# Phase 1 to phase 2 hand-over of the two-phase LRPE block kernel: scratch layout, output-bias load, and early start of the KV transposes and first mixing steps

A Trainium2 kernel in raw Bass, reviewed for correctness before it was run.

## The reference

~~~python
import numpy as np
import jax
import jax.numpy as jnp
def _softmax(x, axis=-1):
    return jax.nn.softmax(x, axis=axis)
def _gelu(x):
    return jax.nn.gelu(x, approximate=True)
def _silu(x):
    return jax.nn.silu(x)
def _sigmoid(x):
    return jax.nn.sigmoid(x)
def _layernorm(x, axis=-1, eps=1e-05):
    m = jnp.mean(x, axis=axis, keepdims=True)
    v = jnp.var(x, axis=axis, keepdims=True)
    return (x - m) / jnp.sqrt(v + eps)
def _scatter_add(tgt, idx, src, axis=0):
    return tgt.at[idx].add(src)
def _segment_sum(src, seg, n):
    return jax.ops.segment_sum(src, seg, n)
kernel_name = 'mk_prb_d1_jaxref_r4_26b9dd'
def setup_inputs(seed: int=0):
    np.random.seed(seed)
    _w = jnp.asarray
    def _L0_attn_setup():
        import jax, jax.numpy as jnp
        import numpy as np
        B, N, D, H = (2, 512, 256, 16)
        DH = D // H
        EPS = 1e-05
        def _lrpe(t, theta, n):
            idx = jnp.arange(n, dtype=t.dtype).reshape(1, n, 1)
            th = theta * idx
            return jnp.concatenate([t * jnp.cos(th), t * jnp.sin(th)], axis=-1)
        key = jax.random.key(seed)
        ks = jax.random.split(key, 8)
        x = jax.random.normal(ks[0], (B, N, D), dtype=jnp.float32)
        context = jax.random.normal(ks[1], (B, N, D), dtype=jnp.float32)
        Wqkvu = jax.random.normal(ks[2], (4 * D, D), dtype=jnp.float32) * 0.02
        bqkvu = jax.random.normal(ks[3], (4 * D,), dtype=jnp.float32) * 0.02
        Wout = jax.random.normal(ks[4], (D, D), dtype=jnp.float32) * 0.02
        bout = jax.random.normal(ks[5], (D,), dtype=jnp.float32) * 0.02
        theta = (10000.0 ** (-2.0 / D * jnp.arange(D, dtype=jnp.float32))).reshape(H, 1, DH)
        ln_w = jnp.ones((D,), dtype=jnp.float32)
        ln_b = jnp.zeros((D,), dtype=jnp.float32)
        return {'x': x, 'context': context, 'Wqkvu': Wqkvu, 'bqkvu': bqkvu, 'Wout': Wout, 'bout': bout, 'theta': theta, 'ln_w': ln_w, 'ln_b': ln_b}
    _L0_attn_in = _L0_attn_setup()
    def _L0_ffn_setup():
        import jax, jax.numpy as jnp
        import numpy as np
        DIM = 256
        def _reference_tuple_inner(x, W_r, W_k, W_v, mu_r, mu_k):
            B, T, C = x.shape
            x_prev = jnp.concatenate([jnp.zeros((B, 1, C), x.dtype), x[:, :-1, :]], axis=1)
            xr = mu_r * x + (1.0 - mu_r) * x_prev
            xk = mu_k * x + (1.0 - mu_k) * x_prev
            r = jax.nn.sigmoid(jnp.einsum('btc,dc->btd', xr, W_r))
            k = jnp.einsum('btc,dc->btd', xk, W_k)
            k_act = jnp.square(jax.nn.relu(k))
            out = r * jnp.einsum('btc,dc->btd', k_act, W_v)
            new_state = x[:, -1, :]
            return (out, new_state)
        key = jax.random.key(seed)
        ks = jax.random.split(key, 6)
        B, T, C = (8, 512, DIM)
        x = jax.random.normal(ks[0], (B, T, C), dtype=jnp.float32)
        s = 1.0 / np.sqrt(C)
        W_r = jax.random.uniform(ks[1], (C, C), jnp.float32, -s, s)
        W_k = jax.random.uniform(ks[2], (C, C), jnp.float32, -s, s)
        W_v = jax.random.uniform(ks[3], (C, C), jnp.float32, -s, s)
        mu_r = jax.random.uniform(ks[4], (C,), jnp.float32)
        mu_k = jax.random.uniform(ks[5], (C,), jnp.float32)
        return {'x': x, 'W_r': W_r, 'W_k': W_k, 'W_v': W_v, 'mu_r': mu_r, 'mu_k': mu_k}
    _L0_ffn_in = _L0_ffn_setup()
    _d = {'L0_attn_x': _L0_attn_in['x'], 'L0_attn_context': _L0_attn_in['context'], 'L0_attn_Wqkvu': _L0_attn_in['Wqkvu'], 'L0_attn_bqkvu': _L0_attn_in['bqkvu'], 'L0_attn_Wout': _L0_attn_in['Wout'], 'L0_attn_bout': _L0_attn_in['bout'], 'L0_attn_theta': _L0_attn_in['theta'], 'L0_attn_ln_w': _L0_attn_in['ln_w'], 'L0_attn_ln_b': _L0_attn_in['ln_b'], 'L0_ffn_W_r': _L0_ffn_in['W_r'], 'L0_ffn_W_k': _L0_ffn_in['W_k'], 'L0_ffn_W_v': _L0_ffn_in['W_v'], 'L0_ffn_mu_r': _L0_ffn_in['mu_r'], 'L0_ffn_mu_k': _L0_ffn_in['mu_k']}
    _x0 = _d['L0_attn_x']
    _d['L0_attn_x'] = jax.random.normal(jax.random.fold_in(jax.random.key(seed), 1), (2, 2048, 256), dtype=_x0.dtype)
    del _x0
    return _d
def reference(L0_attn_x, L0_attn_context, L0_attn_Wqkvu, L0_attn_bqkvu, L0_attn_Wout, L0_attn_bout, L0_attn_theta, L0_attn_ln_w, L0_attn_ln_b, L0_ffn_W_r, L0_ffn_W_k, L0_ffn_W_v, L0_ffn_mu_r, L0_ffn_mu_k):
    def _L0_attn_ref(x, context, Wqkvu, bqkvu, Wout, bout, theta, ln_w, ln_b):
        import jax, jax.numpy as jnp
        import numpy as np
        B, N, D, H = (2, 512, 256, 16)
        DH = D // H
        EPS = 1e-05
        def _lrpe(t, theta, n):
            idx = jnp.arange(n, dtype=t.dtype).reshape(1, n, 1)
            th = theta * idx
            return jnp.concatenate([t * jnp.cos(th), t * jnp.sin(th)], axis=-1)
        b, n, d = x.shape
        qkvu = x @ Wqkvu.T + bqkvu
        q, k, v, u = jnp.split(qkvu, 4, axis=-1)
        tohead = lambda t: t.reshape(b, n, H, DH).transpose(0, 2, 1, 3)
        q, k, v = (tohead(q), tohead(k), tohead(v))
        q = jax.nn.silu(q)
        k = jax.nn.silu(k)
        q = _lrpe(q, theta, n)
        k = _lrpe(k, theta, n)
        qk = jnp.einsum('bhmd,bhnd->bhmn', q, k)
        out = jnp.einsum('bhmn,bhne->bhme', qk, v)
        out = out.transpose(0, 2, 1, 3).reshape(b, n, d)
        mu = jnp.mean(out, axis=-1, keepdims=True)
        var = jnp.var(out, axis=-1, keepdims=True)
        out = (out - mu) * jax.lax.rsqrt(var + EPS) * ln_w + ln_b
        out = u * out
        return out @ Wout.T + bout
    def _L0_ffn_ref(x, W_r, W_k, W_v, mu_r, mu_k):
        import jax, jax.numpy as jnp
        import numpy as np
        DIM = 256
        def _reference_tuple_inner(x, W_r, W_k, W_v, mu_r, mu_k):
            B, T, C = x.shape
            x_prev = jnp.concatenate([jnp.zeros((B, 1, C), x.dtype), x[:, :-1, :]], axis=1)
            xr = mu_r * x + (1.0 - mu_r) * x_prev
            xk = mu_k * x + (1.0 - mu_k) * x_prev
            r = jax.nn.sigmoid(jnp.einsum('btc,dc->btd', xr, W_r))
            k = jnp.einsum('btc,dc->btd', xk, W_k)
            k_act = jnp.square(jax.nn.relu(k))
            out = r * jnp.einsum('btc,dc->btd', k_act, W_v)
            new_state = x[:, -1, :]
            return (out, new_state)
        return _reference_tuple_inner(x, W_r, W_k, W_v, mu_r, mu_k)[0]
    x = L0_attn_x
    xn = _layernorm(x, axis=-1)
    x = x + _L0_attn_ref(xn, L0_attn_context, L0_attn_Wqkvu, L0_attn_bqkvu, L0_attn_Wout, L0_attn_bout, L0_attn_theta, L0_attn_ln_w, L0_attn_ln_b) + _L0_ffn_ref(xn, L0_ffn_W_r, L0_ffn_W_k, L0_ffn_W_v, L0_ffn_mu_r, L0_ffn_mu_k)
    return x
_drawn_inputs = setup_inputs
def setup_inputs(seed=0):
    import zlib
    import numpy as np
    out = dict(_drawn_inputs(seed))
    spreads = {'L0_attn_ln_w': (1.0, 0.6), 'L0_attn_ln_b': (0.0, 0.754)}
    factors = {'L0_attn_bqkvu': 2.781, 'L0_attn_bout': 2.728, 'L0_ffn_W_r': 3.186, 'L0_ffn_mu_r': 6.408}
    for name, (base, spread) in spreads.items():
        noise = np.random.default_rng([zlib.crc32(name.encode()), seed]).standard_normal(out[name].shape)
        drawn = base * np.exp(spread * noise) if base else spread * noise
        out[name] = jnp.asarray(drawn.astype(out[name].dtype))
    for name, factor in factors.items():
        out[name] = (out[name] * factor).astype(out[name].dtype)
    return out
~~~

## The kernel before

This version passed the check below.

Parts that the change does not touch are left out, as marked.

~~~python
from contextlib import ExitStack
import concourse.bass as bass
import numpy as np
from concourse import mybir
F32 = mybir.dt.float32
F32R = mybir.dt.float32r
U32 = mybir.dt.uint32
ALU = mybir.AluOpType
ACT = mybir.ActivationFunctionType
P = 128
EPS = 1e-5
TWO_PI_HI = 6.28125
TWO_PI_LO = float(np.float32(2 * np.pi - 6.28125))
INV_TWO_PI = float(np.float32(1 / (2 * np.pi)))
ROUND = float(1.5 * 2**23)
PI_BELOW = 3.1415925
def lrpe_block_kernel(nc, x, w_qkvu_t, b_qkvu, w_out_t, b_out, theta, ln_w, ln_b,
                      w_r_t, w_k_t, w_v_t, mu_r, mu_k, consts, out):
    B, N, D = x.shape
    C = D // P
    BLK = 512
    T = BLK // P
    NP = N // BLK
    NT = N // P
    G = 64
    SMALL_LOADS = 8
    assert B == 2 and D == 2 * P and T == 4
    x_v = x.rearrange("b (p t i) c -> b p i t c", t=T, i=P)
    out_v = out.rearrange("b (p t i) c -> b p i t c", t=T, i=P)
    with ExitStack() as ctx:
        def sb(name, shape, dt=F32, stack=None):
            return (stack or ctx).enter_context(nc.sbuf_tensor(name, shape, dt))
        def sem(name):
            return ctx.enter_context(nc.semaphore(name))
        xn_t = sb("xn_t", [P, C, B, 1 + N])
        q_t = sb("q_t", [P, C, B, N])
        rot_t = sb("rot_t", [P, 2, C, N])
        mix_hi = sb("mix_hi", [P, 4, C, D], F32R)
        mix_lo = sb("mix_lo", [P, 4, C, D], F32R)
        const = sb("const", [P, P + G + NT])
        cols = sb("cols", [P, 6 * C])
        neg_half = sb("neg_half", [P, T])
        neg_one = sb("neg_one", [P, T])
        eps = sb("eps", [P, T])
        half_pi = sb("half_pi", [P, 1])
        tick = sb("tick", [P, 1])
        stats = sb("stats", [P, T, 6])
        mv = sb("mv", [P, 2, T, 2])
        rstd = sb("rstd", [P, 2, T])
        nmr = sb("nmr", [P, 2, T])
        ident, mask, pos = const[:, 0:P], const[:, P:P + G], const[:, P + G:P + G + NT]
        bq, bu, lnw, lnb, mur, muk = (cols[:, C * i:C * i + C] for i in range(6))
        one = ExitStack()
# ... lines 54 to 56 left out
        w_lo = sb("w_lo", [P, C, 4 * D], F32R, stack=one)
        xn_hi = sb("xn_hi", [P, B, C, BLK], F32R, stack=one)
        xn_lo = sb("xn_lo", [P, B, C, BLK], F32R, stack=one)
        x_in = sb("x_in", [P, B, T, D], stack=one)
        rot = sb("rot", [P, 2, T, D], stack=one)
        k_silu = sb("k_silu", [P, T, D], stack=one)
        k_rot = sb("k_rot", [P, T, 2, D], stack=one)
        v_sb = sb("v_sb", [P, T, D], stack=one)
        u_out = sb("u_out", [P, B, C, BLK], stack=one)
        theta_bc = sb("theta_bc", [P, D], stack=one)
        b_v_bc = sb("b_v_bc", [P, D], stack=one)
        b_row = sb("b_row", [P, D], F32R, stack=one)
        ones_r = sb("ones_r", [P, P], F32R, stack=one)
        kv_acc = sb("kv_acc", [P, B, C, 2, G], stack=one)
        one.close()
        w_raw = w_stage[:].rearrange("p (c n) -> p c n", c=C)
        mix_raw = w_stage[:].rearrange("p (w c n) -> p w c n", w=4, c=C)
        b_raw = q_t[0:1, 0, 0, 0:D]
        two = ExitStack()
        kv_bd = sb("kv_bd", [P, B, 2, C, P], stack=two)
        q_rot = sb("q_rot", [P, 2, C, BLK], stack=two)
        diff = sb("diff", [P, C, BLK], stack=two)
        x_mix = sb("x_mix", [P, C, BLK], stack=two)
        xk_hi = sb("xk_hi", [P, C, BLK], F32R, stack=two)
        xk_lo = sb("xk_lo", [P, C, BLK], F32R, stack=two)
        xr_hi = sb("xr_hi", [P, C, BLK], F32R, stack=two)
        xr_lo = sb("xr_lo", [P, C, BLK], F32R, stack=two)
        k_relu = sb("k_relu", [P, BLK], stack=two)
        k_sq = sb("k_sq", [P, BLK], stack=two)
        ka_hi = sb("ka_hi", [P, C, BLK], F32R, stack=two)
        ka_lo = sb("ka_lo", [P, C, BLK], F32R, stack=two)
        z = sb("z", [P, T, D], stack=two)
        z_aff = sb("z_aff", [P, C, BLK], stack=two)
        u_in = sb("u_in", [P, C, BLK], stack=two)
        gated = sb("gated", [P, C, BLK], stack=two)
        g_hi = sb("g_hi", [P, C, BLK], F32R, stack=two)
        g_lo = sb("g_lo", [P, C, BLK], F32R, stack=two)
        r_tanh = sb("r_tanh", [P, T, D], stack=two)
        y = sb("y", [P, B, T, D], stack=two)
        x_res = sb("x_res", [P, B, T, D], stack=two)
        b_out_bc = sb("b_out_bc", [P, D], stack=two)
        two.close()
        u_dram = nc.dram_tensor("u_dram", [B, C, P, N], F32, kind="Internal").ap()
        bank = [ctx.enter_context(nc.psum_tensor(f"bank{i}", [P, BLK], F32)) for i in range(4)]
        pair_a = ctx.enter_context(nc.psum_tensor("pair_a", [P, 2, BLK], F32))
        pair_b = ctx.enter_context(nc.psum_tensor("pair_b", [P, 2, BLK], F32))
        k_ps, v_ps, rot_ps, kv_ps = bank
        xn_ps, qu_ps = pair_a, pair_b
        o_ps, z_ps = pair_a, pair_b
        kf_ps = bank[0]
        vf_ps = bank[1], bank[2]
        r_ps = bank[2], z_ps[:, 0]
        w_ps = bank[3], z_ps[:, 1]
        x_loaded = [sem(f"x_loaded{b}") for b in range(B)]
        w_loaded = [sem("w_kv_loaded"), sem("w_qu_loaded")]
# ... lines 112 to 158 left out
        block = ctx.enter_context(nc.Block())
        def turns(eng, body):
            body(0, False)
            with eng.Fori(1, NP - 1) as p:
# ... lines 163 to 178 left out
        def _(sp):
            sp.dma_start(x_in[:, 0], x_v[0, 0]).then_inc(x_loaded[0], 16)
            w_v = w_qkvu_t.rearrange("(c p) n -> p c n", p=P)
            sp.dma_start(w_raw[:, :, 0:2 * D], w_v[:, :, 0:2 * D]).then_inc(w_loaded[0], 16)
            sp.dma_start(x_in[:, 1], x_v[1, 0]).then_inc(x_loaded[1], 16)
            sp.dma_start(w_raw[:, :, 2 * D:], w_v[:, :, 2 * D:]).then_inc(w_loaded[1], 16)
            sp.wait_ge(w_hi_ready, 2)
            sp.wait_ge(w_lo_ready, 2)
            for i, w in enumerate((w_r_t, w_k_t, w_v_t, w_out_t)):
                sp.dma_start(mix_raw[:, i], w.rearrange("(c p) n -> p c n", p=P)).then_inc(mix_loaded, 16)
            def phase1(p, last):
                for b in range(B):
                    u = unit(p, b)
                    if not last:
                        sp.wait_ge(xn_transposed, u + 1)
                        sp.dma_start(x_in[:, b], x_v[b, bass.ds(p + 1, 1)].rearrange("o i t c -> i (o t) c")
                                     ).then_inc(x_loaded[b], 16)
                    sp.wait_ge(u_ready, 2 * u + 2)
                    sp.dma_start(u_dram[b, :, :, tokens(p)].rearrange("c p n -> p c n"), u_out[:, b]
                                 ).then_inc(u_spilled[b], 16)
            turns(sp, phase1)
            for b in range(B):
                sp.wait_ge(u_spilled[b], 16 * NP)
            sp.wait_ge(kv_turned, B)
            sp.dma_start(b_out_bc[:], b_out.to_broadcast([P, D])).then_inc(bout_loaded, 16)
            def store(p, b, u):
                sp.wait_ge(y_ready, 2 * u + 2)
                sp.dma_start(out_v[b, bass.ds(p, 1)].rearrange("o i t c -> i (o t) c"), y[:, b]
                             ).then_inc(stored[b], 16)
            def phase2(p, last):
                for b in range(B):
                    u = unit(p, b)
                    wait_for(sp, y_part, 2 * (u - 1))
                    sp.dma_start(x_res[:, b], x_v[b, bass.ds(p, 1)].rearrange("o i t c -> i (o t) c")
                                 ).then_inc(res_loaded[b], 16)
                    wait_for(sp, gated_ready, 2 * u)
                    sp.dma_start(u_in[:], u_dram[b, :, :, tokens(p)].rearrange("c p n -> p c n")
                                 ).then_inc(u_loaded, 16)
                    if has_before(p, b):
                        store(*unit_before(p, b), u - 1)
            turns(sp, phase2)
            store(NP - 1, B - 1, B * NP - 1)
            for b in range(B):
                sp.wait_ge(stored[b], 16 * NP)
        @block.gpsimd
        def _(pool):
            nc.gpsimd.memset(neg_half[:], -0.5).then_inc(pool_step, 1)
            nc.gpsimd.memset(kv_acc[:], 0.0).then_inc(zeroed, 1)
            nc.gpsimd.memset(xn_t[:, :, :, 0:1], 0.0).then_inc(zeroed, 1)
            nc.gpsimd.memset(neg_one[:], -1.0).then_inc(pool_step, 1)
            nc.gpsimd.memset(eps[:], EPS).then_inc(pool_step, 1)
            pool.wait_ge(pool_step, 3)
            def rstd_of(b, ready, base):
                nc.gpsimd.tensor_tensor(rstd[:, b], mv[:, b, :, 1], eps[:], ALU.add).then_inc(pool_step, 1)
                nc.gpsimd.tensor_tensor(nmr[:, b], mv[:, b, :, 0], neg_one[:], ALU.mult).then_inc(pool_step, 1)
                pool.wait_ge(pool_step, base + 2)
                nc.gpsimd.tensor_tensor(rstd[:, b], rstd[:, b], neg_half[:], ALU.pow).then_inc(pool_step, 1)
                pool.wait_ge(pool_step, base + 3)
                nc.gpsimd.tensor_tensor(nmr[:, b], nmr[:, b], rstd[:, b], ALU.mult).then_inc(ready, 1)
            def phase1(p, last):
                for b in range(B):
                    u = unit(p, b)
                    pool.wait_ge(mv_ready, u + 1)
                    rstd_of(b, rstd_ready, 3 + 3 * u)
                    if isinstance(p, int) and p == 0:
                        half = slice(b * 2 * D, (b + 1) * 2 * D)
                        pool.wait_ge(w_hi_ready, b + 1)
                        nc.gpsimd.tensor_tensor(w_lo[:, :, half], w_raw[:, :, half], w_hi[:, :, half].bitcast(F32),
                                                ALU.subtract).then_inc(w_lo_ready, 1)
            turns(pool, phase1)
            pool.wait_ge(mix_hi_ready, 1)
            nc.gpsimd.tensor_tensor(mix_lo[:], mix_raw, mix_hi[:].bitcast(F32), ALU.subtract).then_inc(mix_lo_ready, 1)
            pool.wait_ge(rot_ready, 2 * NP)
            nc.gpsimd.memset(kv_bd[:], 0.0).then_inc(kv_bd_zeroed, 1)
            pool.wait_ge(mix_lo_ready, 1)
            pool.wait_ge(kv_added, B * NP)
            pool.wait_ge(xn_t_ready, B * NP)
            def make_diff(p, b, u):
                wait_for(pool, xr_raw_ready, u)
                nc.gpsimd.tensor_tensor(diff[:], xn_t[:, :, b, tokens(p, 1)], xn_t[:, :, b, tokens(p)],
                                        ALU.subtract).then_inc(diff_ready, 1)
            def xr_low(u):
                pool.wait_ge(xr_raw_ready, u + 1)
                pool.wait_ge(xr_split, 2 * u + 1)
                nc.gpsimd.tensor_tensor(xr_lo[:], x_mix[:], xr_hi[:].bitcast(F32), ALU.subtract).then_inc(xr_split, 1)
            make_diff(0, 0, 0)
            xr_low(0)
            pool.wait_ge(bout_loaded, 16)
            def add_residual(b, u, j):
                pool.wait_ge(xb_ready, u + 1)
                pool.wait_ge(rv_ready, 2 * u + j + 1)
                nc.gpsimd.tensor_tensor(y[:, b, 2 * j:2 * j + 2], y[:, b, 2 * j:2 * j + 2],
                                        x_res[:, b, 2 * j:2 * j + 2], ALU.add).then_inc(y_part, 1)
            def phase2(p, last):
                for b in range(B):
# ... lines 274 to 277 left out
                    if has_before(p, b):
                        add_residual(1 - b, u - 1, 1)
                    pool.wait_ge(mv2_ready, u + 1)
                    rstd_of(b, rstd2_ready, 3 + 3 * B * NP + 3 * u)
                    pool.wait_ge(res_loaded[b], 16 * (p + 1))
                    nc.gpsimd.tensor_tensor(x_res[:, b], x_res[:, b], b_out_bc[:].unsqueeze(1).to_broadcast([P, T, D]),
                                            ALU.add).then_inc(xb_ready, 1)
                    if not end:
                        xr_low(u + 1)
                    add_residual(b, u, 0)
            turns(pool, phase2)
            add_residual(B - 1, B * NP - 1, 1)
        @block.scalar
        def _(act):
            act.dma_start(const[:], consts).then_inc(consts_loaded, 16)
            act.dma_start(theta_bc[:], theta.to_broadcast([P, D])).then_inc(consts_loaded, 16)
            nc.scalar.preload_act_table_set("silu_and_others")
            act.dma_start(b_raw, b_qkvu[:, 0:D]).then_inc(small_loaded, 16)
            act.dma_start(b_v_bc[:], b_qkvu[:, D:2 * D].to_broadcast([P, D])).then_inc(small_loaded, 16)
            col = lambda a: a.rearrange("o (c p) -> p (o c)", p=P)
            with nc.allow_non_contiguous_dma(reason="six columns of a few hundred bytes"):
                for dst, src in ((bq, col(b_qkvu[:, 2 * D:3 * D])), (bu, col(b_qkvu[:, 3 * D:4 * D])),
                                 (lnw, col(ln_w)), (lnb, col(ln_b)), (mur, col(mu_r)), (muk, col(mu_k))):
                    act.dma_start(dst, src).then_inc(small_loaded, 16)
            def keep_xn_t(p, b, u):
                act.wait_ge(xn_transposed, u + 1)
                nc.scalar.activation(xn_t[:, :, b, tokens(p, 1)], xn_ps[:], ACT.Copy).then_inc(xn_t_ready, 1)
            def sin_cos(n):
                act.wait_ge(angle_step, 7 * (n + 1))
                nc.scalar.activation(rot[:, 1], angle[:, 0], ACT.Sin).then_inc(rot_ready, 1)
                nc.scalar.activation(rot[:, 0], angle[:, 1], ACT.Sin, bias=half_pi[:], scale=-1.0).then_inc(rot_ready, 1)
            def keep_rot_t(p, j, count):
                act.wait_ge(rot_transposed, count + 1)
                nc.scalar.activation(rot_t[:, j // C, j % C, tokens(p)], rot_ps[:], ACT.Copy).then_inc(rot_t_ready, 1)
            for i in range(2):
                act.wait_ge(w_loaded[i], 16)
# ... lines 314 to 319 left out
            act.wait_ge(b_row_ready, 1)
            def phase1(p, last):
                for b in range(B):
                    u = unit(p, b)
# ... lines 324 to 334 left out
                    for c in range(C):
                        act.wait_ge(q_proj, 2 * u + c + 1)
                        nc.scalar.activation(q_t[:, c, b, tokens(p)], qu_ps[:, c], ACT.Silu, bias=bq[:, c:c + 1]
                                             ).then_inc(q_ready, 1)
                    for c in range(C):
                        act.wait_ge(u_proj, 2 * u + c + 1)
                        wait_for(act, u_spilled[b], 16 * p)
                        nc.scalar.activation(u_out[:, b, c], qu_ps[:, c], ACT.Identity, bias=bu[:, c:c + 1]
                                             ).then_inc(u_ready, 1)
                    keep_rot_t(p, 2 * b + 1, 4 * p + 2 * b + 1)
                    if last and b == 0:
# ... lines 346 to 371 left out
            def phase2(p, last):
                for b in range(B):
# ... lines 374 to 386 left out
                    gate(u, 0)
                    if not end:
                        split_xk(u + 1)
                    act.wait_ge(rstd2_ready, u + 1)
# ... lines 391 to 394 left out
                    ins.then_inc(z_ready, 1)
                    gate(u, 1)
                    if not end:
                        split_xr(u + 1)
                    for c in range(C):
                        act.wait_ge(z_transposed, u + 1)
                        wait_for(act, gated_ready, 2 * u)
                        nc.scalar.activation(z_aff[:, c], z_ps[:, c], ACT.Identity, bias=lnb[:, c:c + 1],
                                             scale=lnw[:, c:c + 1]).then_inc(aff_ready, 1)
            act.wait_ge(kv_added, B * NP)
            split_xk(0)
            split_xr(0)
            turns(act, phase2)
            split_gated(B * NP - 1)
        @block.vector
        def _(dve):
            count = [0]
            def then(ins):
                count[0] += 1
# ... lines 414 to 433 left out
            def split(p, b, u):
                dve.wait_ge(xn_t_ready, u + 1)
                wait_for(dve, u_proj, 2 * (u - 1))
                nc.vector.tensor_copy(xn_hi[:, b], xn_t[:, :, b, tokens(p, 1)]).then_inc(split_ready, 1)
                dve.wait_ge(split_ready, 2 * u + 1)
                nc.vector.tensor_tensor(xn_lo[:, b], xn_t[:, :, b, tokens(p, 1)], xn_hi[:, b].bitcast(F32),
                                        ALU.subtract).then_inc(split_ready, 1)
            ANGLE_STEPS = 7
            def angles(n, first, end):
                a, k = angle[:, 0], angle[:, 1]
                steps = (
# ... lines 445 to 455 left out
                for i in range(first, end):
                    if i == 0:
                        wait_for(dve, rot_ready, 2 * n)
                    else:
                        dve.wait_ge(angle_step, ANGLE_STEPS * n + i)
# ... lines 461 to 469 left out
            def add_kv(b, u):
                dve.wait_ge(kv_done, u + 1)
                nc.vector.tensor_tensor(kv_acc[:, b], kv_acc[:, b],
                                        kv_ps[:, 0:C * 2 * G].rearrange("p (c s g) -> p c s g", c=C, s=2),
                                        ALU.add).then_inc(kv_added, 1)
            def add_bias_v(u, j):
                dve.wait_ge(v_proj, 2 * u + j + 1)
                wait_for(dve, kv_done, u)
                nc.vector.tensor_tensor(v_sb[:, 2 * j:2 * j + 2], v_ps[:].rearrange("p (t n) -> p t n", t=2),
                                        b_v_bc[:].unsqueeze(1).to_broadcast([P, 2, D]), ALU.add).then_inc(v_ready, 1)
            dve.wait_ge(consts_loaded, 32)
            angles(0, 0, 3)
# ... lines 482 to 492 left out
            def phase1(p, last):
                for b in range(B):
                    u = unit(p, b)
                    end = last and b == 1
                    if not end:
                        norm1(next_unit(p, b)[1], u + 1)
                    for j in range(2):
                        if b == 0 and j == 0:
                            if isinstance(p, int) and p == 0:
                                add_bias_v(u, 0)
                                add_bias_v(u, 1)
                            dve.wait_ge(rot_ready, 2 * p + 2)
                        rotate_k(u, j, b)
                        if not (isinstance(p, int) and u == 0):
                            add_bias_v(u, j)
                    if not end:
                        split(*next_unit(p, b), u + 1)
                    if not last:
                        stats1(p + 1, b, u + 2)
                        angles(p + 1, *((0, 4) if b == 0 else (4, ANGLE_STEPS)))
                    add_kv(b, u)
            turns(dve, phase1)
            dve.wait_ge(kv_bd_zeroed, 1)
            for b in range(B):
                dve.wait_ge(kv_turned, b + 1)
                turned = bank[b][:, 0:C * P].rearrange("p (c e) -> p c e", c=C)
                for cs in range(2):
                    for h in range(2):
                        rows, src, e = slice(G * h, G * h + G), slice(G * cs, G * cs + G), slice(G * h, G * h + G)
                        ins = nc.vector.tensor_tensor(kv_bd[rows, b, cs, :, e], turned[src, :, e],
                                                      mask[src].unsqueeze(1).to_broadcast([G, C, G]), ALU.mult)
                ins.then_inc(kv_bd_ready, 1)
            def rotate_q(p, b, u, *parts):
                wait_for(dve, o_done, 2 * u)
                for cs in parts:
                    nc.vector.tensor_tensor(q_rot[:, cs], q_t[:, :, b, tokens(p)], rot_t[:, cs, :, tokens(p)],
                                            ALU.mult).then_inc(q_rot_ready, 1)
            def mixed(mu, p, b, u, ready):
# ... lines 531 to 534 left out
                ins.then_inc(ready, 1)
            def xk_raw(p, b, u):
                wait_for(dve, xr_split, 2 * u)
                mixed(muk, p, b, u, xk_raw_ready)
            def xk_low(u):
                dve.wait_ge(xk_split, 2 * u + 1)
                nc.vector.tensor_tensor(xk_lo[:], x_mix[:], xk_hi[:].bitcast(F32), ALU.subtract).then_inc(xk_split, 1)
# ... lines 542 to 548 left out
                                        ).then_inc(ka_lo_ready, 1)
            def gated_low(u):
                dve.wait_ge(g_hi_ready, 2 * u + 2)
                nc.vector.tensor_tensor(g_lo[:], gated[:], g_hi[:].bitcast(F32), ALU.subtract).then_inc(g_lo_ready, 1)
            def finish(p, b, u, j):
                dve.wait_ge(w_done, 2 * u + j + 1)
                dve.wait_ge(y_part, 2 * u + j + 1)
                nc.vector.tensor_tensor(y[:, b, 2 * j:2 * j + 2], w_ps[j][:].rearrange("p (t n) -> p t n", t=2),
                                        y[:, b, 2 * j:2 * j + 2], ALU.add).then_inc(y_ready, 1)
            dve.wait_ge(q_ready, 2 * B * NP)
            dve.wait_ge(u_ready, 2 * B * NP)
            dve.wait_ge(rot_t_ready, 4 * NP)
            xk_raw(0, 0, 0)
            rotate_q(0, 0, 0, 0, 1)
            xk_low(0)
            xr_raw(0, 0, 0)
            def phase2(p, last):
                for b in range(B):
                    u = unit(p, b)
                    end = last and b == 1
                    def gate_v(j):
                        dve.wait_ge(vf_done, 2 * u + j + 1)
                        dve.wait_ge(tanh_ready, 2 * u + j + 1)
                        if j == 0:
                            wait_for(dve, stored[b], 16 * p)
                        nc.vector.scalar_tensor_tensor(y[:, b, 2 * j:2 * j + 2], r_tanh[:, 2 * j:2 * j + 2], 1.0,
                                                       vf_ps[j][:].rearrange("p (t n) -> p t n", t=2),
                                                       ALU.add, ALU.mult).then_inc(rv_ready, 1)
                    for j in range(2):
# ... lines 578 to 580 left out
                        for i in range(2):
                            nc.vector.bn_stats(stats[:, 2 * j + i], o_ps[:, j, i * D:(i + 1) * D]).then_inc(stats_ready, 1)
                        if j == 0 and has_before(p, b):
                            gated_low(u - 1)
                    dve.wait_ge(stats_ready, T * (B * NP + u + 1))
                    nc.vector.memset(tick[:], 0.0)
                    for t in range(T):
                        ins = nc.vector.bn_aggr(mv[:, b, t], stats[:, t])
                    ins.then_inc(mv2_ready, 1)
                    ka_low(u, 1)
                    if not end:
                        xk_raw(*next_unit(p, b), u + 1)
                        rotate_q(*next_unit(p, b), u + 1, 0)
                    if has_before(p, b):
                        finish(*unit_before(p, b), u - 1, 0)
                    if not end:
                        xk_low(u + 1)
                    if has_before(p, b):
                        finish(*unit_before(p, b), u - 1, 1)
                    if not end:
                        xr_raw(*next_unit(p, b), u + 1)
                        rotate_q(*next_unit(p, b), u + 1, 1)
                    gate_v(0)
                    gate_v(1)
# ... lines 605 to 615 left out
        def _(pe):
            K0, V0, Q0, U0 = 0, D, 2 * D, 3 * D
            def turn_xn(b, u):
                pe.wait_ge(xn_ready, u + 1)
                wait_for(pe, xn_t_ready, u)
                for c in range(C):
                    for t in range(T):
                        ins = nc.tensor.transpose(xn_ps[:, c, t * P:(t + 1) * P], x_in[:, b, t, c * P:(c + 1) * P], ident)
                ins.then_inc(xn_transposed, 1)
            def tile_pair(ps, b, j, w0, bias):
                if bias:
                    nc.tensor.matmul(ps[:], ones_r[:], b_row[:].unsqueeze(1).to_broadcast([P, 2, D]),
                                     start=True, stop=False)
                for i in range(2):
                    t = 2 * j + i
                    for c in range(C):
                        for x_part, w_part in ((xn_hi, w_hi), (xn_hi, w_lo), (xn_lo, w_hi)):
                            ins = nc.tensor.matmul(ps[:, i * D:(i + 1) * D], x_part[:, b, c, t * P:(t + 1) * P],
                                                   w_part[:, c, w0:w0 + D],
                                                   start=not bias and c == 0 and x_part is xn_hi and w_part is w_hi,
                                                   stop=(i == 1 or not bias) and c == C - 1 and x_part is xn_lo)
                return ins
            def channels(ps, b, w0):
                for c in range(C):
                    for w_part, x_part in ((w_hi, xn_hi), (w_lo, xn_hi), (w_hi, xn_lo)):
                        ins = nc.tensor.matmul(ps, w_part[:, c, w0:w0 + P], x_part[:, b, c],
                                               start=c == 0 and w_part is w_hi and x_part is xn_hi,
                                               stop=c == C - 1 and x_part is xn_lo)
                return ins
            def turn_rot(j, count):
                wait_for(pe, rot_t_ready, count)
                for t in range(T):
                    ins = nc.tensor.transpose(rot_ps[:, t * P:(t + 1) * P],
                                              rot[:, j // C, t, (j % C) * P:(j % C + 1) * P], ident)
                ins.then_inc(rot_transposed, 1)
            pe.wait_ge(consts_loaded, 32)
            turn_xn(0, 0)
            pe.wait_ge(zeroed, 4)
            pe.wait_ge(w_hi_ready, 1)
            pe.wait_ge(w_lo_ready, 1)
            pe.wait_ge(b_row_ready, 1)
            def phase1(p, last):
                for b in range(B):
                    u = unit(p, b)
                    pe.wait_ge(split_ready, 2 * u + 2)
                    for j in range(2):
                        wait_for(pe, k_silu_ready, 2 * u + j)
                        tile_pair(k_ps, b, j, K0, True).then_inc(k_proj, 1)
                        wait_for(pe, v_ready, 2 * u + j)
                        tile_pair(v_ps, b, j, V0, False).then_inc(v_proj, 1)
                    if not (last and b == 1):
                        turn_xn(next_unit(p, b)[1], u + 1)
                    if b == 0:
                        pe.wait_ge(rot_ready, 2 * p + 2)
                    turn_rot(2 * b, 4 * p + 2 * b)
                    pe.wait_ge(w_hi_ready, 2)
                    pe.wait_ge(w_lo_ready, 2)
                    for c in range(C):
                        wait_for(pe, u_ready, 2 * u)
                        channels(qu_ps[:, c], b, Q0 + c * P).then_inc(q_proj, 1)
                    for c in range(C):
                        pe.wait_ge(q_ready, 2 * u + c + 1)
                        channels(qu_ps[:, c], b, U0 + c * P).then_inc(u_proj, 1)
                    turn_rot(2 * b + 1, 4 * p + 2 * b + 1)
                    pe.wait_ge(v_ready, 2 * u + 2)
                    pe.wait_ge(k_rot_ready, 2 * u + 2)
                    wait_for(pe, kv_added, u)
                    for t in range(T):
                        for c in range(C):
                            for h in range(2):
                                d0 = c * P + h * G
                                ins = nc.tensor.matmul(
                                    kv_ps[h * G:(h + 1) * G, c * 2 * G:(c + 1) * 2 * G],
                                    v_sb[:, t, d0:d0 + G], k_rot[:, t, :, d0:d0 + G],
                                    start=t == 0 and c == 0, stop=t == T - 1, skip_group_check=True)
                    ins.then_inc(kv_done, 1)
            turns(pe, phase1)
            for b in range(B):
                pe.wait_ge(kv_added, B * NP)
                for c in range(C):
                    ins = nc.tensor.transpose(bank[b][:, c * P:(c + 1) * P],
                                              kv_acc[:, b, c].rearrange("p s g -> p (s g)"), ident)
                ins.then_inc(kv_turned, 1)
            W_R, W_K, W_V, W_O = range(4)
            def rows(ps, x_hi, x_lo, w, j):
                for i in range(2):
                    t = 2 * j + i
                    for c in range(C):
                        for x_part, w_part in ((x_hi, mix_hi), (x_hi, mix_lo), (x_lo, mix_hi)):
                            ins = nc.tensor.matmul(ps[:, i * D:(i + 1) * D], x_part[:, c, t * P:(t + 1) * P],
                                                   w_part[:, w, c],
                                                   start=c == 0 and x_part is x_hi and w_part is mix_hi,
                                                   stop=c == C - 1 and x_part is x_lo)
                return ins
            pe.wait_ge(mix_hi_ready, 1)
            pe.wait_ge(mix_lo_ready, 1)
            def project(u, j):
                pe.wait_ge(g_hi_ready, 2 * u + 2)
                pe.wait_ge(g_lo_ready, u + 1)
                wait_for(pe, y_ready, 2 * u)
                rows(w_ps[j], g_hi, g_lo, W_O, j).then_inc(w_done, 1)
            def phase2(p, last):
                for b in range(B):
# ... lines 719 to 728 left out
                    def mix_k(o):
                        wait_for(pe, relu_done, 2 * u + o)
                        for c in range(C):
                            for w_part, x_part in ((mix_hi, xk_hi), (mix_lo, xk_hi), (mix_hi, xk_lo)):
                                ins = nc.tensor.matmul(kf_ps[:], w_part[:, W_K, c, o * P:(o + 1) * P], x_part[:, c],
                                                       start=c == 0 and w_part is mix_hi and x_part is xk_hi,
                                                       stop=c == C - 1 and x_part is xk_lo)
                        ins.then_inc(kf_done, 1)
                    def mix_r(j):
# ... lines 738 to 740 left out
                        rows(r_ps[j], xr_hi, xr_lo, W_R, j).then_inc(r_done, 1)
                    def mix_v(j):
                        if j == 0:
                            wait_for(pe, rv_ready, 2 * u)
                        else:
                            pe.wait_ge(tanh_ready, 2 * u + 1)
                        rows(vf_ps[j], ka_hi, ka_lo, W_V, j).then_inc(vf_done, 1)
                    pe.wait_ge(xk_split, 2 * u + 2)
                    mix_k(0)
                    if isinstance(p, int) and p == 0 and b == 0:
                        pe.wait_ge(kv_bd_ready, B)
                    pe.wait_ge(q_rot_ready, 2 * u + 2)
                    wait_for(pe, z_ready, u)
                    attend(0)
                    mix_k(1)
                    attend(1)
                    pe.wait_ge(xr_split, 2 * u + 2)
                    for j in range(2):
                        mix_r(j)
                        if has_before(p, b):
                            project(u - 1, j)
                    pe.wait_ge(ka_hi_ready, 2 * u + 2)
                    pe.wait_ge(ka_lo_ready, 2 * u + 2)
                    mix_v(0)
                    mix_v(1)
                    pe.wait_ge(z_ready, u + 1)
                    for c in range(C):
                        if c == 0:
                            pe.wait_ge(tanh_ready, 2 * u + 2)
                        else:
                            wait_for(pe, y_ready, 2 * u)
                        for t in range(T):
                            ins = nc.tensor.transpose(z_ps[:, c, t * P:(t + 1) * P], z[:, t, c * P:(c + 1) * P], ident)
                    ins.then_inc(z_transposed, 1)
            turns(pe, phase2)
            for j in range(2):
                project(B * NP - 1, j)
def kernel(L0_attn_x, L0_attn_context, L0_attn_Wqkvu, L0_attn_bqkvu, L0_attn_Wout, L0_attn_bout, L0_attn_theta,
# ... lines 779 to 809 left out
    args = [nc.dram_tensor(n, a.shape, mybir.dt.from_np(a.dtype), kind="ExternalInput").ap() for n, a in arrays.items()]
    out = nc.dram_tensor("out", x.shape, mybir.dt.from_np(x.dtype), kind="ExternalOutput").ap()
# ... lines 812 to 815 left out
~~~

## The change

The change shortens the seam between the projection phase and the attention/FFN phase. The phase 2 tensors are re-ordered over the phase 1 scratch so that each overlays a buffer that is free early. The output bias gets a permanent home and an early load. Broad waits on `kv_added` and `kv_turned` are dropped, so the first residual and `u` loads, the first `xk` mix and the first `q` rotation start inside the last unit. The KV transposes are split per batch: batch 0 goes into `xn_ps[:, 0]` during the last phase 1 unit, and batch 1 into `w_ps[0]` during the first phase 2 unit.

~~~diff
--- before.py
+++ after.py
@@ -38,8 +38,9 @@
         mix_hi = sb("mix_hi", [P, 4, C, D], F32R)
         mix_lo = sb("mix_lo", [P, 4, C, D], F32R)
         const = sb("const", [P, P + G + NT])
         cols = sb("cols", [P, 6 * C])
+        b_out_bc = sb("b_out_bc", [P, D])
         neg_half = sb("neg_half", [P, T])
         neg_one = sb("neg_one", [P, T])
         eps = sb("eps", [P, T])
         half_pi = sb("half_pi", [P, 1])
@@ -73,29 +74,28 @@
         mix_raw = w_stage[:].rearrange("p (w c n) -> p w c n", w=4, c=C)
         b_raw = q_t[0:1, 0, 0, 0:D]
         two = ExitStack()
         kv_bd = sb("kv_bd", [P, B, 2, C, P], stack=two)
-        q_rot = sb("q_rot", [P, 2, C, BLK], stack=two)
         diff = sb("diff", [P, C, BLK], stack=two)
         x_mix = sb("x_mix", [P, C, BLK], stack=two)
         xk_hi = sb("xk_hi", [P, C, BLK], F32R, stack=two)
         xk_lo = sb("xk_lo", [P, C, BLK], F32R, stack=two)
         xr_hi = sb("xr_hi", [P, C, BLK], F32R, stack=two)
+        q_rot = sb("q_rot", [P, 2, C, BLK], stack=two)
         xr_lo = sb("xr_lo", [P, C, BLK], F32R, stack=two)
         k_relu = sb("k_relu", [P, BLK], stack=two)
         k_sq = sb("k_sq", [P, BLK], stack=two)
         ka_hi = sb("ka_hi", [P, C, BLK], F32R, stack=two)
         ka_lo = sb("ka_lo", [P, C, BLK], F32R, stack=two)
+        x_res = sb("x_res", [P, B, T, D], stack=two)
         z = sb("z", [P, T, D], stack=two)
         z_aff = sb("z_aff", [P, C, BLK], stack=two)
         u_in = sb("u_in", [P, C, BLK], stack=two)
         gated = sb("gated", [P, C, BLK], stack=two)
+        r_tanh = sb("r_tanh", [P, T, D], stack=two)
         g_hi = sb("g_hi", [P, C, BLK], F32R, stack=two)
         g_lo = sb("g_lo", [P, C, BLK], F32R, stack=two)
-        r_tanh = sb("r_tanh", [P, T, D], stack=two)
         y = sb("y", [P, B, T, D], stack=two)
-        x_res = sb("x_res", [P, B, T, D], stack=two)
-        b_out_bc = sb("b_out_bc", [P, D], stack=two)
         two.close()
         u_dram = nc.dram_tensor("u_dram", [B, C, P, N], F32, kind="Internal").ap()
         bank = [ctx.enter_context(nc.psum_tensor(f"bank{i}", [P, BLK], F32)) for i in range(4)]
         pair_a = ctx.enter_context(nc.psum_tensor("pair_a", [P, 2, BLK], F32))
@@ -196,12 +196,9 @@
                     sp.wait_ge(u_ready, 2 * u + 2)
                     sp.dma_start(u_dram[b, :, :, tokens(p)].rearrange("c p n -> p c n"), u_out[:, b]
                                  ).then_inc(u_spilled[b], 16)
             turns(sp, phase1)
-            for b in range(B):
-                sp.wait_ge(u_spilled[b], 16 * NP)
-            sp.wait_ge(kv_turned, B)
-            sp.dma_start(b_out_bc[:], b_out.to_broadcast([P, D])).then_inc(bout_loaded, 16)
+            sp.wait_ge(xn_transposed, B * NP)
             def store(p, b, u):
                 sp.wait_ge(y_ready, 2 * u + 2)
                 sp.dma_start(out_v[b, bass.ds(p, 1)].rearrange("o i t c -> i (o t) c"), y[:, b]
                              ).then_inc(stored[b], 16)
@@ -210,8 +207,10 @@
                     u = unit(p, b)
                     wait_for(sp, y_part, 2 * (u - 1))
                     sp.dma_start(x_res[:, b], x_v[b, bass.ds(p, 1)].rearrange("o i t c -> i (o t) c")
                                  ).then_inc(res_loaded[b], 16)
+                    if isinstance(p, int) and p == 0:
+                        sp.wait_ge(u_spilled[b], 16 * NP)
                     wait_for(sp, gated_ready, 2 * u)
                     sp.dma_start(u_in[:], u_dram[b, :, :, tokens(p)].rearrange("c p n -> p c n")
                                  ).then_inc(u_loaded, 16)
                     if has_before(p, b):
@@ -245,14 +244,12 @@
                         pool.wait_ge(w_hi_ready, b + 1)
                         nc.gpsimd.tensor_tensor(w_lo[:, :, half], w_raw[:, :, half], w_hi[:, :, half].bitcast(F32),
                                                 ALU.subtract).then_inc(w_lo_ready, 1)
             turns(pool, phase1)
+            pool.wait_ge(rot_ready, 2 * NP)
+            nc.gpsimd.memset(kv_bd[:], 0.0).then_inc(kv_bd_zeroed, 1)
             pool.wait_ge(mix_hi_ready, 1)
             nc.gpsimd.tensor_tensor(mix_lo[:], mix_raw, mix_hi[:].bitcast(F32), ALU.subtract).then_inc(mix_lo_ready, 1)
-            pool.wait_ge(rot_ready, 2 * NP)
-            nc.gpsimd.memset(kv_bd[:], 0.0).then_inc(kv_bd_zeroed, 1)
-            pool.wait_ge(mix_lo_ready, 1)
-            pool.wait_ge(kv_added, B * NP)
             pool.wait_ge(xn_t_ready, B * NP)
             def make_diff(p, b, u):
                 wait_for(pool, xr_raw_ready, u)
                 nc.gpsimd.tensor_tensor(diff[:], xn_t[:, :, b, tokens(p, 1)], xn_t[:, :, b, tokens(p)],
@@ -298,8 +295,9 @@
             with nc.allow_non_contiguous_dma(reason="six columns of a few hundred bytes"):
                 for dst, src in ((bq, col(b_qkvu[:, 2 * D:3 * D])), (bu, col(b_qkvu[:, 3 * D:4 * D])),
                                  (lnw, col(ln_w)), (lnb, col(ln_b)), (mur, col(mu_r)), (muk, col(mu_k))):
                     act.dma_start(dst, src).then_inc(small_loaded, 16)
+            act.dma_start(b_out_bc[:], b_out.to_broadcast([P, D])).then_inc(bout_loaded, 16)
             def keep_xn_t(p, b, u):
                 act.wait_ge(xn_transposed, u + 1)
                 nc.scalar.activation(xn_t[:, :, b, tokens(p, 1)], xn_ps[:], ACT.Copy).then_inc(xn_t_ready, 1)
             def sin_cos(n):
@@ -400,9 +398,8 @@
                         act.wait_ge(z_transposed, u + 1)
                         wait_for(act, gated_ready, 2 * u)
                         nc.scalar.activation(z_aff[:, c], z_ps[:, c], ACT.Identity, bias=lnb[:, c:c + 1],
                                              scale=lnw[:, c:c + 1]).then_inc(aff_ready, 1)
-            act.wait_ge(kv_added, B * NP)
             split_xk(0)
             split_xr(0)
             turns(act, phase2)
             split_gated(B * NP - 1)
@@ -509,14 +506,20 @@
                         split(*next_unit(p, b), u + 1)
                     if not last:
                         stats1(p + 1, b, u + 2)
                         angles(p + 1, *((0, 4) if b == 0 else (4, ANGLE_STEPS)))
+                    if end:
+                        dve.wait_ge(kv_bd_zeroed, 1)
+                        block_diagonal(0, xn_ps[:, 0])
+                        xk_raw(0, 0, 0)
+                        dve.wait_ge(u_proj, 2 * B * NP)
+                        dve.wait_ge(rot_t_ready, 4 * (NP - 1))
+                        rotate_q(0, 0, 0, 0, 1)
+                        xk_low(0)
                     add_kv(b, u)
-            turns(dve, phase1)
-            dve.wait_ge(kv_bd_zeroed, 1)
-            for b in range(B):
+            def block_diagonal(b, turned):
                 dve.wait_ge(kv_turned, b + 1)
-                turned = bank[b][:, 0:C * P].rearrange("p (c e) -> p c e", c=C)
+                turned = turned[:, 0:C * P].rearrange("p (c e) -> p c e", c=C)
                 for cs in range(2):
                     for h in range(2):
                         rows, src, e = slice(G * h, G * h + G), slice(G * cs, G * cs + G), slice(G * h, G * h + G)
                         ins = nc.vector.tensor_tensor(kv_bd[rows, b, cs, :, e], turned[src, :, e],
@@ -554,14 +557,9 @@
                 dve.wait_ge(w_done, 2 * u + j + 1)
                 dve.wait_ge(y_part, 2 * u + j + 1)
                 nc.vector.tensor_tensor(y[:, b, 2 * j:2 * j + 2], w_ps[j][:].rearrange("p (t n) -> p t n", t=2),
                                         y[:, b, 2 * j:2 * j + 2], ALU.add).then_inc(y_ready, 1)
-            dve.wait_ge(q_ready, 2 * B * NP)
-            dve.wait_ge(u_ready, 2 * B * NP)
-            dve.wait_ge(rot_t_ready, 4 * NP)
-            xk_raw(0, 0, 0)
-            rotate_q(0, 0, 0, 0, 1)
-            xk_low(0)
+            turns(dve, phase1)
             xr_raw(0, 0, 0)
             def phase2(p, last):
                 for b in range(B):
                     u = unit(p, b)
@@ -587,8 +585,11 @@
                     for t in range(T):
                         ins = nc.vector.bn_aggr(mv[:, b, t], stats[:, t])
                     ins.then_inc(mv2_ready, 1)
                     ka_low(u, 1)
+                    if isinstance(p, int) and p == 0 and b == 0:
+                        dve.wait_ge(rot_t_ready, 4 * NP)
+                        block_diagonal(1, w_ps[0])
                     if not end:
                         xk_raw(*next_unit(p, b), u + 1)
                         rotate_q(*next_unit(p, b), u + 1, 0)
                     if has_before(p, b):
@@ -641,8 +642,14 @@
                         ins = nc.tensor.matmul(ps, w_part[:, c, w0:w0 + P], x_part[:, b, c],
                                                start=c == 0 and w_part is w_hi and x_part is xn_hi,
                                                stop=c == C - 1 and x_part is xn_lo)
                 return ins
+            def turn_kv(b, ps):
+                pe.wait_ge(kv_added, 2 * NP - 1 + b)
+                for c in range(C):
+                    ins = nc.tensor.transpose(ps[:, c * P:(c + 1) * P],
+                                              kv_acc[:, b, c].rearrange("p s g -> p (s g)"), ident)
+                ins.then_inc(kv_turned, 1)
             def turn_rot(j, count):
                 wait_for(pe, rot_t_ready, count)
                 for t in range(T):
                     ins = nc.tensor.transpose(rot_ps[:, t * P:(t + 1) * P],
@@ -664,8 +671,11 @@
                         wait_for(pe, v_ready, 2 * u + j)
                         tile_pair(v_ps, b, j, V0, False).then_inc(v_proj, 1)
                     if not (last and b == 1):
                         turn_xn(next_unit(p, b)[1], u + 1)
+                    else:
+                        pe.wait_ge(xn_t_ready, B * NP)
+                        turn_kv(0, xn_ps[:, 0])
                     if b == 0:
                         pe.wait_ge(rot_ready, 2 * p + 2)
                     turn_rot(2 * b, 4 * p + 2 * b)
                     pe.wait_ge(w_hi_ready, 2)
@@ -689,14 +699,8 @@
                                     v_sb[:, t, d0:d0 + G], k_rot[:, t, :, d0:d0 + G],
                                     start=t == 0 and c == 0, stop=t == T - 1, skip_group_check=True)
                     ins.then_inc(kv_done, 1)
             turns(pe, phase1)
-            for b in range(B):
-                pe.wait_ge(kv_added, B * NP)
-                for c in range(C):
-                    ins = nc.tensor.transpose(bank[b][:, c * P:(c + 1) * P],
-                                              kv_acc[:, b, c].rearrange("p s g -> p (s g)"), ident)
-                ins.then_inc(kv_turned, 1)
             W_R, W_K, W_V, W_O = range(4)
             def rows(ps, x_hi, x_lo, w, j):
                 for i in range(2):
                     t = 2 * j + i
@@ -746,15 +750,17 @@
                             pe.wait_ge(tanh_ready, 2 * u + 1)
                         rows(vf_ps[j], ka_hi, ka_lo, W_V, j).then_inc(vf_done, 1)
                     pe.wait_ge(xk_split, 2 * u + 2)
                     mix_k(0)
-                    if isinstance(p, int) and p == 0 and b == 0:
-                        pe.wait_ge(kv_bd_ready, B)
+                    if isinstance(p, int) and p == 0:
+                        pe.wait_ge(kv_bd_ready, b + 1)
                     pe.wait_ge(q_rot_ready, 2 * u + 2)
                     wait_for(pe, z_ready, u)
                     attend(0)
                     mix_k(1)
                     attend(1)
+                    if isinstance(p, int) and p == 0 and b == 0:
+                        turn_kv(1, w_ps[0])
                     pe.wait_ge(xr_split, 2 * u + 2)
                     for j in range(2):
                         mix_r(j)
                         if has_before(p, b):
~~~

## The check

The check is the build for the chip, then a run in the instruction-level simulator with its race detector on. The run must end, and the outputs must be finite and agree with the reference within bounds. The ways it can end:

A. it passes
B. a data race: two accesses to the same memory (SBUF, PSUM or DRAM) that nothing orders, a PSUM bank conflict among them
C. a semaphore race: a wait that different increments can meet, or an increment or clear that is not ordered with a wait and can change what the wait sees
D. deadlock or hang: instructions wait on each other for ever, whether the build finds the cycle, the simulator stops, or the run times out
E. NaN or inf turns up in an output or on the way
F. wrong values: finite, but they differ from the reference by more than the check allows
G. a read of memory that was never written or still holds another tile's data, or an access out of bounds
H. the build refuses the kernel: no space, an operand or instruction that the hardware rules do not allow, or a check of the builder such as low-precision accumulation
I. the chip stops the program with an error

## The review, before the run

Offsets are fp32 words per partition from the start of the shared scratch. The three omitted tensors before `w_lo` are taken as `angle`, `w_stage` and `w_hi`, 2048 words each, which fits the waits used.

**Phase 1 layout.** `w_lo` 6144, `xn_hi` 8192, `xn_lo` 10240, `x_in` 12288, `rot` 14336, `k_silu` 16384–17408, `k_rot` 17408, `v_sb` 19456, `u_out` 20480–22528, then small rows, `kv_acc` 23424–23936.

**New phase 2 layout.** `kv_bd` 0, `diff` 1024, `x_mix` 2048, `xk_hi` 3072, `xk_lo` 4096, `xr_hi` 5120, `q_rot` 6144, `xr_lo` 8192, `ka_hi` 10240, `x_res` 12288, `z` 14336, `z_aff` 15360, `u_in` 16384–17408, `gated` 17408, `r_tanh` 18432, `g_hi` 19456, `g_lo` 20480, `y` 21504–23552.

**Doubtful 1: `u_in` over `k_silu`.**
- Before, SP waited `kv_turned` for both batches, which covered every phase 1 reader. Now the first `u_in` load follows only `xn_transposed >= B*NP`, `u_spilled[0] >= 16*NP` and, by SP order, `u_ready >= 4*NP`.
- The last unit is u = 2NP-1. Its `u_ready` comes from ACT after `u_proj`.
- Before that projection PE has waited `v_ready >= 2u+1`. That covers DVE only through `add_bias_v(u, 0)`, hence `rotate_k(u, 0)`.
- PE waits `k_rot_ready, 2 * u + 2` only after the u projection.
- So `rotate_k(u, 1)`, which reads the second half of `k_silu`, has no path to the DMA that overwrites it. Only timing separates them.

**Doubtful 2: `y[:, 0]` over `u_out[:, 1]`.**
- Both occupy 21504–22528. The last spill of `u_out[:, 1]` is a DMA read that ends at `u_spilled[1] = 16*NP`.
- ACT's last wait on it is `16 * p` = 16(NP-1). SP waits for the final count only at p = 0, b = 1.
- DVE writes `y[:, 0]` in unit 0 through `gate_v(0)`, after `vf_done`, `tanh_ready` and an empty `stored` wait. None of these derives from that spill.
- The old code waited both `u_spilled` counts before any phase 2 load.
- The Trainium skill's DMA page says the data has landed only at the full completion count, so SP having issued the spill orders nothing.

**Checked and safe.**
- `x_res` exactly covers `x_in`; `xn_transposed` at B*NP closes all its readers.
- `kv_bd` and `diff` cover `angle`; `rot_ready, 2 * NP` precedes both.
- `x_mix` and `xk_hi` cover `w_stage`; `diff_ready` follows `mix_lo` in Pool order. This relies on in-order Pool completion now that the `mix_lo_ready` wait is gone.
- `xk_lo`, `xr_hi` and `q_rot` cover the split weights; `u_proj, 2 * B * NP` precedes their writes, and also implies all `q_ready`.
- `z`/`z_aff` over `rot`, `gated`/`r_tanh` over `k_rot`, and `g_hi` over `v_sb` are ordered through later PE, DVE and ACT steps.
- `y[:, 1]` touches `kv_acc` batch 0 only after it is turned. `kv_acc` batch 1 starts at 23680, above `y`.
- PSUM: `xn_ps[:, 0]` is free after `xn_t_ready, B * NP` and is reused by `attend` only after `kv_bd_ready` 1. `w_ps[0]` is rewritten after the last `kv_added`, and `project` follows `kv_bd_ready` 2.
- Deadlock: DVE's new block before the last `add_kv` needs `kv_turned` 1, `diff_ready`, the last `u_proj` and `xk_split`. None of these needs the last `kv_added`, since ACT and Pool lost that wait.
- `rot_t_ready` at 4(NP-1) covers tokens of p = 0, and the full count is awaited before the next rotation.
- `block_diagonal` is defined before the moved `turns(dve, phase1)` runs.
- Space: about 53158 words (212,632 bytes) against the about 208 KiB usable on trn2 per the Trainium skill's SBUF page. It is tight, but fits with 32-byte padding.
- Numerics are unchanged.

**Least trust:** SP's entry into phase 2, where `kv_turned` and the joint `u_spilled` wait were removed. Values would probably be right by timing, but an ordering-based detector should object, probably first at `u_in` against `k_silu`.

A 0.15, B 0.74, C 0.01, D 0.03, E 0.01, F 0.01, G 0.01, H 0.04, I 0.00

Forecast: B

## The result

The version failed with a data race.

~~~text
RaceCondition: Single-core race (core 0)
WRITE(u_in) without proper synchronization with prior op READ(k_silu) which is DVE instruction #207, but this WRITE is only synchronized with DVE instructions through #205. The current op is SDMA packets on HWDGE queue of SP (qSPDynamicHW) engines 0,1,2,3,4,5,6,7,8,9,10,11,12,13,14,15 (#23 on engine 0).
Prior Instruction I-1379 : DVE TensorTensor out=[dt.float32@k_rot_set+1280:[[2048, 128], [512, 2], [1, 256]]] in=[dt.float32@k_silu_set+512:[[1024, 128], [1, 512]], dt.float32@rot_set+1536:[[2048, 128], [1, 512]]] op=AluOpType.mult  update:S[k_rot_ready]++1
Current Instruction I-124 :  SP DMACopy wait:S[u_spilled0]>=64 out=[dt.float32@u_in_set:[[1024, 128], [512, 2], [1, 512]]] in=[dt.float32@u_dram_set:[[2048, 128], [262144, 2], [1, 512]]] queue=qSPDynamicHW mode=Copy oob_is_err=True cce_op=AluOpType.bypass single_packet=False ant_dge_precooked=True  update:S[u_loaded]+=16
~~~

## The repair

A later version passed the same check. Against the failing version:

~~~diff
--- before.py
+++ after.py
@@ -204,18 +204,19 @@
                              ).then_inc(stored[b], 16)
             def phase2(p, last):
                 for b in range(B):
                     u = unit(p, b)
                     wait_for(sp, y_part, 2 * (u - 1))
                     sp.dma_start(x_res[:, b], x_v[b, bass.ds(p, 1)].rearrange("o i t c -> i (o t) c")
                                  ).then_inc(res_loaded[b], 16)
                     if isinstance(p, int) and p == 0:
                         sp.wait_ge(u_spilled[b], 16 * NP)
+                        sp.wait_ge(k_rot_ready, 2 * B * NP)
                     wait_for(sp, gated_ready, 2 * u)
                     sp.dma_start(u_in[:], u_dram[b, :, :, tokens(p)].rearrange("c p n -> p c n")
                                  ).then_inc(u_loaded, 16)
                     if has_before(p, b):
                         store(*unit_before(p, b), u - 1)
             turns(sp, phase2)
             store(NP - 1, B - 1, B * NP - 1)
             for b in range(B):
                 sp.wait_ge(stored[b], 16 * NP)
@@ -561,18 +562,21 @@
             turns(dve, phase1)
             xr_raw(0, 0, 0)
             def phase2(p, last):
                 for b in range(B):
                     u = unit(p, b)
                     end = last and b == 1
                     def gate_v(j):
                         dve.wait_ge(vf_done, 2 * u + j + 1)
                         dve.wait_ge(tanh_ready, 2 * u + j + 1)
+                        if isinstance(p, int) and u == 0 and j == 0:
+                            for spilled in u_spilled:
+                                dve.wait_ge(spilled, 16 * NP)
                         if j == 0:
                             wait_for(dve, stored[b], 16 * p)
                         nc.vector.scalar_tensor_tensor(y[:, b, 2 * j:2 * j + 2], r_tanh[:, 2 * j:2 * j + 2], 1.0,
                                                        vf_ps[j][:].rearrange("p (t n) -> p t n", t=2),
                                                        ALU.add, ALU.mult).then_inc(rv_ready, 1)
                     for j in range(2):
                         if j == 0:
                             ka_low(u, 0)
                         dve.wait_ge(o_done, 2 * u + j + 1)
~~~

## Which parts matter

Each of these was run through the same check:

- only the part of the repair at lines 213 to 213 (from `wait_for(sp, gated_ready, 2 * u)`) of the failing version: failed with a data race ("RaceCondition: Single-core race (core 0) / WRITE(y) without proper synchronization with prior op READ(u_out) that updates u_spilled1 to 64, but this WRITE only waited on u_spilled1 >= 48. The prior op is SDMA packets on HWDGE queue of SP (qSPDynamicHW) engines 0,1,2,3,4,5,6,7,8,9,10,11,12,13,14,15 (#21 on engine 0). / Prior Instruction I-120 :  SP DMACopy wait:S[u_ready]>=16 out=[dt.float32@u_dram_set+525824:[[2048, 128], [262144, 2], [1, 512]]] in=[dt.float32@u_out_set+1024:[[2048, 128], [512, 2], [1, 512]]] queue=qSPDynamicHW mode=Copy oob_is_err=True ")
- only the part of the repair at lines 570 to 570 (from `if j == 0:`) of the failing version: failed with a data race, as before

## Why

**What changed.** Both phases share one scratch area. The edit re-ordered the phase 2 tensors over it and moved SP's waits on the two `u_spilled` counts into its first two phase 2 units and removed `sp.wait_ge(kv_turned, B)`. In the old code each batch's KV transpose followed `pe.wait_ge(kv_added, B * NP)`. DVE makes the last of those increments after its last `rotate_k`, so the old SP wait covered every read of `k_silu`. The replacement, `sp.wait_ge(xn_transposed, B * NP)`, covers the readers of `x_in` but not `rotate_k` in the last unit.

**First race: `u_in` over `k_silu`.** By the printed shapes, and with the three left-out phase 1 tensors taken as 2048 words each, x_res (2048 words), z and z_aff (1024 each) start level with `x_in`. That puts `u_in` exactly under `k_silu`. In the old order it lay under the first half of `rot`.

With N = 2048 and BLK = 512, NP is 4, so there are 8 units and the last is u = 7. The chain that reaches the load in that unit is:
- DVE runs `rotate_k(7, 0)`, `add_bias_v(7, 0)`, `rotate_k(7, 1)`, `add_bias_v(7, 1)`.
- PE waits `v_ready` for 2u + 1 = 15 before its second V projection, which reaches `add_bias_v(7, 0)`.
- PE then runs the U projections, ACT raises `u_ready` to 16, and SP spills and moves on.
- PE waits `pe.wait_ge(k_rot_ready, 2 * u + 2)` only after those projections.

So nothing on the path to the load covers `rotate_k(7, 1)`. The message fits. The unordered read is at `k_silu_set+512`, the second half, and carries `update:S[k_rot_ready]++1`. DVE is known only through #205 while the read is #207. That #205 is `add_bias_v(7, 0)` fits the order, but the body of `rotate_k` is left out.

**Second race: `y[:, 0]` over `u_out[:, 1]`.** By the same sizes `y` starts 1024 words into `u_out`, so its batch 0 half covers `u_out[:, 1]`. In the old order `y` lay over `v_sb` and `u_out[:, 0]`. The last spill of `u_out[:, 1]` raises `u_spilled1` to 64. The highest count of it known to reach DVE is that of ACT's `wait_for(act, u_spilled[b], 16 * p)`, which is 48 at p = 3. SP waits for 64 only at p = 0, b = 1, and `gate_v(0)` of unit 0 does not depend on that. The partial run prints these numbers: 64 against `u_spilled1 >= 48`.

**The repair.** `sp.wait_ge(k_rot_ready, 2 * B * NP)` waits for 16, two increments for each of 8 units. The last one comes from the very instruction the tool named. It stands before the first `u_in` load. Its second execution at b = 1 is already met.

The loop in `gate_v` makes DVE wait for 64 on both spill semaphores before the first write of `y`. Both parts are real semaphore waits on the old readers, so they cure the races and do not merely quiet the check.

The part runs show that neither suffices. With only the SP line, the check fails on `y` against `u_out`. With only the `gate_v` lines, it fails as before.

**Not settled.** The wait on `u_spilled[0]` in `gate_v` may be superfluous. By the sizes `u_out[:, 0]` lies under `g_lo`, and SP already waits for that spill before loading `u_in`. Dropping it was not run. Restoring the old SP waits in the new layout was also not run. Whether they would order the `y` write depends partly on left-out lines.

## On a chip

Nothing on a chip would hold these writes back either: the Trainium skill's architecture overview says the engines run in parallel, joined only by semaphores, and calls unsynchronised access to the same memory a real hazard. A late `rotate_k` would read `u` data as `k`, and a late spill would store `y` values as `u`, giving wrong numbers. By the code much work lies between each pair, so the accesses may seldom meet, but no run shown measures that.

## The review in hindsight

The forecast was B and the tool reported exactly the pair the review put first, `u_in` against `k_silu`.

The deciding step was to follow the SP load back through `u_ready` and `u_proj` to the last DVE increment PE had seen, and to notice "PE waits `k_rot_ready, 2 * u + 2` only after the u projection." That isolated the second half of `k_silu`, which is the half in the message.

The second finding, `y[:, 0]` over `u_out[:, 1]` with ACT's wait at 16(NP-1), is the race the partial run exposed, with 48 against 64. Computing word offsets for both layouts made both findings possible.

One thin spot is its contrast for the second pair, "The old code waited both `u_spilled` counts before any phase 2 load." It does not say that `y` had itself moved. In the old order `y[:, 0]` lay over `v_sb`, so the new layout is part of that fault; whether the lost wait is part of it too was not run. The forecast did not depend on it.

## What to carry to other kernels

When a broad wait at a phase boundary is replaced by narrower ones, and scratch tensors are re-ordered at the same time, compute the new overlays in words. For each pair, follow each engine's first new write back to the last old access by every engine and DMA queue. A semaphore chain covers an engine only up to the instruction whose increment was waited on; here it ended one `rotate_k` short. A DMA that reads the old buffer is over only at its full completion count, and the engine that overwrites needs a path from that count or from a later completion that covers it. After one race is closed, look for the next, since this version held two independent ones.
